# A change to a kernel

A Trainium2 kernel in raw Bass. Each change is traced through the code before it is run; then its result is given, and at the end why.

## The inputs

From the reference program:

~~~python
kernel_name = 'mk_adj_resnorm_d2_adj_r2_8bcbf5'
~~~

The reference program's inputs, by name, type and shape:

~~~text
x: float32 [512, 128]
adj: int32 [512, 512]
L0_gnn_edge_table: float32 [262144, 128]
L0_gnn_w_ih: float32 [384, 128]
L0_gnn_w_hh: float32 [384, 128]
L0_gnn_b_ih: float32 [384]
L0_gnn_b_hh: float32 [384]
L1_gnn_W: float32 [4, 128, 32]
L1_gnn_a: float32 [4, 64, 1]
~~~

## The kernel

This version passes the check below. Parts that the changes do not touch are left out, as marked.

~~~python
from contextlib import ExitStack
import concourse.bass as bass
from concourse import mybir
F32 = mybir.dt.float32
F16 = mybir.dt.float16
BF16 = mybir.dt.bfloat16
U32 = mybir.dt.uint32
I32 = mybir.dt.int32
ALU = mybir.AluOpType
ACT = mybir.ActivationFunctionType
P = 128
EPS = 1e-5
# ... lines 13 to 15 left out
CAP = 320
NC = 10
# ... lines 18 to 21 left out
def build_gnn(nc, x, adj, edge_table, w_ih, w_hh, b_ih, b_hh, w_gat, a_gat, out):
    N, H = x.shape
    Q = N // P
    NH, _, D = w_gat.shape
# ... lines 26 to 31 left out
    with ExitStack() as ctx:
        def sb(name, shape, dt=F32):
            return ctx.enter_context(nc.sbuf_tensor(name, shape, dt))
        def ps(name, shape, dt=F32):
            return ctx.enter_context(nc.psum_tensor(name, shape, dt))
        def sem(name):
            return ctx.enter_context(nc.semaphore(name))
# ... lines 39 to 44 left out
        wcc = sb("wcc", [P, H + 2 * NH])
# ... lines 46 to 49 left out
        ident = sb("ident", [P, P])
# ... lines 51 to 71 left out
        both = sb("both", [P, 2])
# ... lines 73 to 84 left out
        empty = sb("empty", [P, Q])
        erow = sb("erow", [1, Q, P])
# ... lines 87 to 99 left out
        mv = sb("mv", [P, Q, 2])
        epsv = sb("epsv", [P, Q])
        mhalf = sb("mhalf", [P, Q])
        rstd = sb("rstd", [P, Q])
        x1 = sb("x1", [P, Q, H])
# ... lines 105 to 117 stand in the diff
        z2 = sb("z2", [P, 8 * NH])
        zs = sb("zs", [P, 2, 2, NH])
        zmax_f = sb("zmax_f", [16, VS])
        zmax = sb("zmax", [16, VS])
        zd = sb("zd", [P, NC, NH])
        vals = sb("vals", [P, NC, HV])
        dinv = sb("dinv", [P, Q, NH])
        hp = sb("hp", [P, Q, H])
        y2 = sb("y2", [P, Q, H])
        out_sb = sb("out_sb", [P, Q, H])
# ... lines 128 to 137 left out
        vm = T_flat[:, 0:NH * N].rearrange("p (n j) -> p n j", n=NH)
        e_sb = T_flat[:, NH * N:2 * NH * N].rearrange("p (n j) -> p n j", n=NH)
        p_sb = prod_flat[:, 0:NH * N].rearrange("p (n j) -> p n j", n=NH)
        pT = prod_flat[:, NH * N:2 * NH * N].rearrange("p (n q i) -> p n q i", n=NH, q=Q)
        vmax = sb("vmax", [P, NH])
        m1 = sb("m1", [P, NH])
# ... lines 144 to 149 stand in the diff
        r_ps = tiles4[0]
        z_ps = tiles4[1]
        in_ps = tiles4[2]
        y_ps = tiles4[3]
        sel_bank = [bank[2], bank[3]]
        x_bank = [bank[4], bank[5]]
        base_bank = bank[5][:, 0:4]
        idx_bank = bank[7]
# ... lines 158 to 164 stand in the diff
        def rows_of(t):
            return rowhot[:, tile_at(t):tile_at(t) + CAP]
        def rows_at(c):
            first = tile_at(c // 2) + (0, P, 64, P + 64)[c % 4]
            return rowhot[:, first:first + P]
        def tail_rows(t):
            first = tile_at(t) + (2 * P, -64)[t % 2]
            return rowhot[:, first:first + P]
        def tail_slots(t):
            first = tile_at(t) + (2 * P, 0)[t % 2]
            return rowhot[:, first:first + 64]
        def slots_of(c):
            if c < 8:
                first = (c // 4) * 2 * CAP + (0, 1, 3, 4)[c % 4] * P
            else:
                first = (c - 8) * 2 * CAP + 2 * P
# ... lines 181 to 196 left out
        s_x = sem("s_x"); s_adj = [sem(f"s_adj{q}") for q in range(Q)]; s_whh = sem("s_whh"); s_wih = sem("s_wih")
        s_bias = sem("s_bias"); s_ac = sem("s_ac")
        s_c0 = sem("s_c0"); s_cmask = sem("s_cmask"); s_cid = sem("s_cid"); s_ctri = sem("s_ctri"); s_slotc = sem("s_slotc")
        s_cidx = sem("s_cidx"); s_rw0 = sem("s_rw0"); s_rw = sem("s_rw"); s_head = sem("s_head"); s_tw = sem("s_tw")
        s_ones = sem("s_ones"); s_gap = sem("s_gap"); s_toff = sem("s_toff"); s_pad = sem("s_pad")
        s_scan = sem("s_scan"); s_base = sem("s_base"); s_basec = sem("s_basec"); s_held = sem("s_held")
        s_pos = sem("s_pos"); s_row = sem("s_row"); s_sel = sem("s_sel"); s_col = sem("s_col")
        s_idxp = sem("s_idxp"); s_idx = sem("s_idx"); s_edge = [sem(f"s_edge{c}") for c in range(NC)]
        s_xhi = sem("s_xhi"); s_xres = sem("s_xres"); s_xmid = sem("s_xmid"); s_xlo = sem("s_xlo")
        s_xTp = sem("s_xTp"); s_xT = sem("s_xT"); s_hhp = sem("s_hhp"); s_hhT = sem("s_hhT"); s_ihp = sem("s_ihp")
        s_ihT = sem("s_ihT"); s_abd = sem("s_abd"); s_wap = sem("s_wap"); s_wa = sem("s_wa")
        s_sq = sem("s_sq"); s_totp = sem("s_totp"); s_flag = sem("s_flag"); s_emp = sem("s_emp"); s_erp = sem("s_erp")
        s_er = sem("s_er"); s_rrp = sem("s_rrp"); s_rr = sem("s_rr"); s_new = sem("s_new")
        s_xg = sem("s_xg"); s_xgc = sem("s_xgc"); s_ep = sem("s_ep"); s_agg = sem("s_agg"); s_aggT = sem("s_aggT")
        s_gr = sem("s_gr"); s_gn = sem("s_gn"); s_gz = sem("s_gz"); s_tr = sem("s_tr"); s_tz = sem("s_tz")
# ... lines 212 to 219 stand in the diff
        s_dv = sem("s_dv"); s_out = sem("s_out")
        s_T = [sem(f"s_T{b}") for b in range(NBUF)]; s_adjf = sem("s_adjf"); s_adjTp = sem("s_adjTp")
        s_adjT = sem("s_adjT"); s_prod = sem("s_prod"); s_acol = sem("s_acol"); s_dagg = sem("s_dagg")
        s_daggc = sem("s_daggc"); s_wide = sem("s_wide"); s_neg = sem("s_neg"); s_hc = sem("s_hc"); s_v = sem("s_v")
        s_e = sem("s_e"); s_p = sem("s_p"); s_pt = sem("s_pt"); s_ptc = sem("s_ptc"); s_att = sem("s_att")
        s_ri = sem("s_ri"); s_dd = sem("s_dd")
# ... lines 226 to 230 left out
        def _(sp):
            for q in range(2):
                sp.dma_start(adj_i[:, q], adj_v[:, q]).then_inc(s_adj[q], 16)
            sp.dma_start(x_il[:], x.rearrange("(p q) h -> p q h", q=Q)).then_inc(s_x, 16)
            for q in range(2, Q):
                sp.dma_start(adj_i[:, q], adj_v[:, q]).then_inc(s_adj[q], 16)
            sp.dma_start(whh_sb[:], w_hh.rearrange("(g p) h -> p g h", p=P)).then_inc(s_whh, 16)
            sp.dma_start(wih_sb[:], w_ih.rearrange("(g p) h -> p g h", p=P)).then_inc(s_wih, 16)
# ... lines 239 to 244 left out
            sp.wait_ge(s_flag, 1)
            sparse = sp.value_load(flag[0:1, 0:1], min_val=0, max_val=1)
            with sp.If(sparse == 0):
                for b in range(NBUF):
                    sp.dma_start(T_buf[:, b], T_v[b * G:(b + 1) * G].rearrange("i p f -> p i f")).then_inc(s_T[b], 16)
                with sp.Fori(0, NGROUP // NBUF - 1) as it:
                    for b in range(NBUF):
# ... lines 252 to 257 stand in the diff
            sp.wait_ge(s_out, 32)
        @block.gpsimd
        def _(pool):
# ... lines 261 to 278 left out
            nc.gpsimd.affine_select(out=headmask[:], in_=headmask[:], compare_op=ALU.is_ge, fill=0.0, base=0,
                                    pattern=[[-D, NH]], channel_multiplier=1).then_inc(s_cmask, 1)
# ... lines 281 to 284 left out
            nc.gpsimd.affine_select(out=headmask[:], in_=headmask[:], compare_op=ALU.is_ge, fill=0.0, base=D - 1,
                                    pattern=[[D, NH]], channel_multiplier=-1).then_inc(s_head, 1)
# ... lines 287 to 294 left out
            with pool.If(sparse == 0):
                pool.wait_ge(s_adjT, Q)
                with pool.Fori(0, NGROUP // 2) as it:
                    for par in range(2):
                        pool.wait_ge(s_dagg, it * 2 + AHEAD)
                        src = adjT.rearrange("p j (q i) -> p j q i", q=Q)[:, :, :, bass.ds(it * 2 + par, 1)]
                        nc.gpsimd.tensor_copy(acol[:, par].unsqueeze(3), src).then_inc(s_acol, 1)
            for g in range(2):
# ... lines 303 to 310 stand in the diff
                act.dma_start(bias_i[:], b_ih.rearrange("(g p) -> p g", p=P)).then_inc(s_bias, 16)
                act.dma_start(bias_h[:], b_hh.rearrange("(g p) -> p g", p=P)).then_inc(s_bias, 16)
            act.wait_ge(s_pad, 1)
            nc.scalar.activation(warm[:], warm[:], ACT.Tanh)
            act.wait_ge(s_x, 16)
            nc.scalar.copy(x3[:, 0], x_il[:]).then_inc(s_xhi, 1)
            act.wait_ge(s_xTp, 1)
            nc.scalar.copy(xT[:].rearrange("h t p -> h (t p)"), bank[6]).then_inc(s_xT, 1)
# ... lines 319 to 322 left out
            def keep_xr(k):
                act.wait_ge(s_xg, k + 1)
                n = 4 * P if len(XGROUP[k]) == 2 else 3 * P
                nc.scalar.copy(xr[:, k].rearrange("p f h -> p (f h)")[:, 0:n], x_bank[k % 2][:, 0:n]).then_inc(s_xgc, 1)
            act.wait_ge(s_hhp, 1)
            nc.scalar.copy(whhT[:].rearrange("h g p -> h (g p)"), bank[0][:, 0:3 * P]).then_inc(s_hhT, 1)
            act.wait_ge(s_xres, 1)
            nc.scalar.copy(x3[:, 1], xres[:]).then_inc(s_xmid, 1)
# ... lines 331 to 333 left out
            nc.scalar.copy(wT[:].rearrange("h g p -> h (g p)"), bank[1]).then_inc(s_ihT, 1)
# ... lines 335 to 337 left out
            nc.scalar.copy(wa, bank[1][:, 0:2 * NH]).then_inc(s_wa, 1)
# ... lines 339 to 345 left out
            def gates(g):
                ts = slice(2 * g, 2 * g + 2)
                act.wait_ge(s_gr, g + 1)
                nc.scalar.activation(g_r[:, ts], r_ps[:, ts], ACT.Tanh, bias=bias_rz[:, 0:1], scale=0.5).then_inc(s_tr, 1)
                act.wait_ge(s_gz, g + 1)
                nc.scalar.activation(g_z[:, ts], z_ps[:, ts], ACT.Tanh, bias=bias_rz[:, 1:2], scale=0.5).then_inc(s_tz, 1)
                act.wait_ge(s_npre, g + 1)
# ... lines 353 to 369 stand in the diff
                def keep_agg(g):
# ... lines 371 to 381 stand in the diff
                keep_xr(3)
                keep_xr(4)
# ... lines 384 to 403 stand in the diff
                    nc.scalar.copy(adjT[:, j], bank[4 + j % 2]).then_inc(s_adjT, 1)
                nc.scalar.copy(aggT[:, Q - 1, P - 1:P], ident[:, 0:1]).then_inc(s_daggc, AHEAD)
                with act.Fori(0, NGROUP // 2) as it:
                    for par in range(2):
                        act.wait_ge(s_dagg, it * 2 + par + 1 + AHEAD)
                        dst = aggT[:, :, bass.ds(it * 2 + par, 1)]
                        nc.scalar.copy(dst, bank[6 + par][:, 0:G].unsqueeze(2)).then_inc(s_daggc, 1)
                for g in range(2):
# ... lines 412 to 418 stand in the diff
                        nc.scalar.activation(p_sb[:, n], e_sb[:, n], ACT.Exp, bias=nmax[:, n:n + 1],
                                             accum_out=rsum[:, n:n + 1]).then_inc(s_p, 1)
        @block.tensor
        def _(pe):
# ... lines 423 to 488 left out
            def hidden(k, at):
                pe.wait_ge(s_xT, 1)
                pe.wait_ge(s_hhT, 1)
                return nc.tensor.matmul(at, whhT[:, k], xT[:].rearrange("h t p -> h (t p)"), start=True, stop=(k == 2),
                                        skip_group_check=True)
            def gates(g):
                agg = aggT[:, 2 * g:2 * g + 2].rearrange("h t p -> h (t p)")
                cols = slice(2 * g * P, (2 * g + 2) * P)
                nc.tensor.matmul(bank[0][:, cols], wT[:, 0], agg, start=False, stop=True, skip_group_check=True)\
                    .then_inc(s_gr, 1)
                pe.wait_ge(s_col, NC)
                nc.tensor.matmul(bank[2][:, cols], wT[:, 2], agg, start=True, stop=True, skip_group_check=True)\
                    .then_inc(s_gn, 1)
                nc.tensor.matmul(bank[1][:, cols], wT[:, 1], agg, start=False, stop=True, skip_group_check=True)\
                    .then_inc(s_gz, 1)
            def raw_x1(g):
                pe.wait_ge(s_yT, g + 1)
                if g == 1:
                    pe.wait_ge(s_x1, 2)
# ... lines 508 to 510 left out
            def project(g):
                pe.wait_ge(s_wcc, 1)
                for i in range(2):
                    mm = nc.tensor.matmul(proj_bank[g][:, i], yT[:, 2 * g + i], wcc[:], start=True, stop=True)
                mm.then_inc(s_proj, 1)
            def transpose_x1():
                pe.wait_ge(s_x1, Q)
# ... lines 518 to 529 stand in the diff
            base(0)
            select(0)
            select(1)
            pe.wait_ge(s_x, 16)
            for t in range(Q):
                mm = nc.tensor.transpose(bank[6][:, t * P:(t + 1) * P], x_il[:, t], ident[:])
# ... lines 536 to 553 left out
            nc.tensor.transpose(bank[1][:, 3 * P:4 * P], wcat[:, 0:H], ident[:]).then_inc(s_ihp, 1)
# ... lines 555 to 589 left out
            with pe.If(sparse == 1):
                def aggregate(g):
# ... lines 592 to 595 left out
                    first = True
                    for c in ORDER[5 * g:5 * g + 5]:
# ... lines 598 to 602 left out
                        else:
                            both_rT = xr[:, group_of(c), 1:3].rearrange("s t p -> s (t p)")
                            mm = nc.tensor.matmul(bank[6][:, 0:2 * P], eprod[:, c], both_rT, start=False, stop=False,
                                                  skip_group_check=True)
                        first = False
# ... lines 608 to 617 left out
                for t in range(Q):
                    first = 64 * (1 - t % 2)
                    mm = nc.tensor.matmul(bank[7][0:16, first:first + CAP], row_w[:, 16 * t:16 * t + 16], rows_of(t),
                                          start=(t == 0), stop=(t == Q - 1), skip_group_check=True)
                mm.then_inc(s_rrp, 1)
# ... lines 623 to 638 stand in the diff
                        pe.wait_ge(s_xgc, len(XGROUP))
                    for c in range(NC):
                        at = z_at(c)
                        for jb in range(2 * g, 2 * g + 2):
                            mm = nc.tensor.matmul(at, cols_at(jb, c), u3[:, jb, 0:NH].rearrange("p n k -> p (n k)"),
                                                  start=(g == 0 and c == 0 and jb == 0), stop=False, skip_group_check=True)
                        if 4 * g <= c < 4 * g + 4:
                            mm = nc.tensor.matmul(at, rows_at(c), u3[:, c // 2, NH:2 * NH].rearrange("p n k -> p (n k)"),
                                                  start=False, stop=False, skip_group_check=True)
                        if c == 8 + g:
                            for hf in range(2):
                                mm = nc.tensor.matmul(at, tail_rows(2 * g + hf),
                                                      u3[:, 2 * g + hf, NH:2 * NH].rearrange("p n k -> p (n k)"),
                                                      start=False, stop=False, skip_group_check=True)
                    if g == 1:
                        mm.then_inc(s_z, 1)
                def gather_h(g, s, chunks):
                    for c in chunks:
                        for jb in range(2 * g, 2 * g + 2):
                            mm = nc.tensor.matmul(hg_at(c), cols_at(jb, c), h3[:, s, jb],
# ... lines 659 to 687 stand in the diff
                for hf in range(2):
                    at = (2 * P + 64, 0)[hf]
# ... lines 690 to 716 stand in the diff
                mm.then_inc(s_num, 1)
            with pe.Else():
                pe.wait_ge(s_adjf, 1)
# ... lines 720 to 740 left out
                for g in range(2):
                    if g == 1:
                        pe.wait_ge(s_npre, 1)
                        pe.wait_ge(s_tz, 1)
                    gates(g)
                    raw_x1(g)
# ... lines 747 to 753 stand in the diff
                    mm = nc.tensor.matmul(bank[n], wa_wide[:, n], x1T,
                                          start=True, stop=True)
                mm.then_inc(s_v, 1)
                pe.wait_ge(s_x1n, 1)
# ... lines 758 to 771 left out
        def _(dve):
            chain = [0]
            def link(ins):
                chain[0] += 1
                ins.then_inc(s_dv, 1)
                dve.wait_ge(s_dv, chain[0])
            nc.vector.memset(upper16[:], 0.0).then_inc(s_c0, 1)
            nc.vector.memset(ident16[:], 0.0).then_inc(s_c0, 1)
            nc.vector.memset(ident[:], 0.0).then_inc(s_c0, 1)
            nc.vector.memset(headmask[:], 1.0).then_inc(s_c0, 1)
            nc.vector.memset(warm[:], 0.0).then_inc(s_pad, 1)
            nc.vector.memset(row_w[:], 0.0).then_inc(s_rw0, 1)
            nc.vector.memset(ones_f[:], 1.0).then_inc(s_ones, 1)
# ... lines 785 to 790 stand in the diff
            nc.vector.memset(margin[:, 2:3], -0.75)
            nc.vector.memset(meanrow[:, H:HV], 1.0)
# ... lines 793 to 797 left out
            for t in range(Q):
                part = slice(64 * (t % 2), 64 * (t % 2) + 64)
                nc.vector.memset(tile_off[part, t // 2:t // 2 + 1], float(N * t)).then_inc(s_toff, 1)
            dve.wait_ge(s_cid, 2)
            nc.vector.tensor_tensor(upto16[:], upper16[:], ident16[:], ALU.add).then_inc(s_tw, 1)
# ... lines 803 to 807 left out
            def keep_base(t):
                dve.wait_ge(s_base, t + 1)
                nc.vector.tensor_tensor(tot_in[:, 0:4, t], base_bank, margin[:], ALU.add).then_inc(s_basec, 1)
# ... lines 811 to 814 left out
            def positions(t):
# ... lines 816 to 819 left out
                nc.vector.scalar_tensor_tensor(posm[:, t % 2], prefix[:, t], tot_in[:, 1, t:t + 1], adj_i[:, t],
                                               ALU.add, ALU.mult).then_inc(s_pos, 1)
# ... lines 822 to 824 left out
            def col_onehot(k):
# ... lines 826 to 833 left out
                nc.vector.tensor_tensor(colhot[:, :, slots_of(c)], src.rearrange("p (j s) -> p j s", j=Q),
                                        want.unsqueeze(1).broadcast_to([P, Q, P]), ALU.is_equal).then_inc(s_col, 1)
# ... lines 836 to 859 left out
            nc.vector.tensor_tensor(xres[:], x_il[:], x3[:, 0], ALU.subtract).then_inc(s_xres, 1)
# ... lines 861 to 871 left out
            nc.vector.tensor_tensor(x3[:, 2], xres[:], x3[:, 1], ALU.subtract).then_inc(s_xlo, 1)
# ... lines 873 to 876 left out
            nc.vector.tensor_scalar(a_bd[:, 1], headmask[:], a_col[:, 1:2], None, ALU.mult).then_inc(s_abd, 1)
# ... lines 878 to 887 left out
            nc.vector.tensor_scalar(empty[:], tot_in[:, 3], 0.0, None, ALU.is_equal).then_inc(s_emp, 1)
# ... lines 889 to 893 left out
            nc.vector.tensor_tensor(wcc[:], wcat[:], bank[1][:, 0:H + 2 * NH], ALU.subtract).then_inc(s_wcc, 1)
# ... lines 895 to 897 left out
            nc.vector.scalar_tensor_tensor(flag[:], most[:], float(CAP), same[:], ALU.is_le, ALU.mult).then_inc(s_flag, 1)
            dve.wait_ge(s_bias, 32)
            link(nc.vector.tensor_tensor(bias_rz[:], bias_i[:, 0:2], bias_h[:, 0:2], ALU.add))
            nc.vector.tensor_scalar(bias_rz[:], bias_rz[:], 0.5, None, ALU.mult).then_inc(s_brz, 1)
            def gated(g):
                ts = slice(2 * g, 2 * g + 2)
                dve.wait_ge(s_tr, g + 1)
# ... lines 905 to 907 left out
                nc.vector.scalar_tensor_tensor(g_n[:, ts], g_t[:, ts], 0.5, in_ps[:, ts], ALU.mult, ALU.add)\
                    .then_inc(s_npre, 1)
            def mixed(g, link):
                ts = slice(2 * g, 2 * g + 2)
                dve.wait_ge(s_tz, g + 1)
# ... lines 913 to 915 left out
                nc.vector.tensor_tensor(yT[:, ts], g_t2[:, ts], g_t[:, ts], ALU.subtract).then_inc(s_yT, 1)
            def moments(g, link):
                dve.wait_ge(s_yp, g + 1)
                for t in range(2 * g, 2 * g + 2):
                    ins = nc.vector.bn_stats(st6[:, t, 0], y_ps[:, t])
                link(ins)
                for t in range(2 * g, 2 * g + 2):
                    ins = nc.vector.bn_aggr(mv[:, t], st6[:, t, 0:1])
                link(ins)
                nc.vector.tensor_scalar(epsv[:, 2 * g:2 * g + 2], mv[:, 2 * g:2 * g + 2, 1], 4 * EPS, None, ALU.add)\
                    .then_inc(s_var, 1)
            def keep_u(g):
                ts = slice(2 * g, 2 * g + 2)
                dve.wait_ge(s_proj, g + 1)
                dve.wait_ge(s_rstd, g + 1)
                nc.vector.tensor_tensor(u_sb[:, ts], proj_bank[g][:, :, H:H + 2 * NH],
                                        rstd[:, ts].unsqueeze(2).broadcast_to([P, 2, 2 * NH]), ALU.mult).then_inc(s_u, 1)
            def normalise(g):
# ... lines 934 to 958 stand in the diff
            with dve.If(sparse == 1):
                def product(k):
                    c = ORDER[k]
                    dve.wait_ge(s_xgc, group_of(c) + 1)
                    dve.wait_ge(s_edge[c], 16)
                    nc.vector.tensor_tensor(eprod[:, c], edge[:, c], xg_at(c), ALU.mult).then_inc(s_ep, 1)
# ... lines 965 to 986 stand in the diff
                product(5)
# ... lines 988 to 1011 stand in the diff
                nc.vector.scalar_tensor_tensor(z2[:].rearrange("p (c n) -> p c n", n=NH), z_sb[:, 0:8], SLOPE, z_sb[:, 0:8],
                                               ALU.mult, ALU.max)
                for hf in range(2):
                    part = slice(64 * hf, 64 * hf + 64)
# ... lines 1016 to 1022 stand in the diff
                    .then_inc(s_zf, 1)
                dve.wait_ge(s_zf, 1)
                nc.vector.tensor_tensor_scan(zmax[:, ::-1], newrow[:, VS:0:-1], zmax_f[:, ::-1], 0.0, ALU.add, ALU.max)\
                    .then_inc(s_zm, 1)
                dve.wait_ge(s_mT, 1)
                nc.vector.tensor_tensor(zd[:, 0:8].rearrange("p (t k) n -> p k t n", k=2),
                                        z2[:].rearrange("p (k t n) -> p k t n", k=2, t=Q),
                                        z_bank[:, 0:32].rearrange("p (k t n) -> p k t n", k=2, t=Q), ALU.subtract)
                for hf in range(2):
                    part = slice(64 * hf, 64 * hf + 64)
                    ins = nc.vector.tensor_tensor(zd[part, 8:NC], zs[part, :, hf],
                                                  z_bank[part, 32:48].rearrange("p (g k n) -> p g k n", g=2, k=2)[:, :, hf],
                                                  ALU.subtract)
                ins.then_inc(s_zd, 1)
                dve.wait_ge(s_pe, 1)
                for b, cs in enumerate((slice(0, 4), slice(8, 10), slice(4, 8))):
                    dve.wait_ge(s_hg, b + 1)
                    n = cs.stop - cs.start
                    nc.vector.tensor_tensor(vals[:, cs, 0:H].rearrange("p c (n d) -> p c n d", n=NH),
                                            (bank[0], bank[7], bank[1])[b][:, 0:n * P]
                                            .rearrange("p (c n d) -> p c n d", c=n, n=NH),
                                            vals[:, cs, H:HV].unsqueeze(3).broadcast_to([P, n, NH, D]), ALU.mult)\
                        .then_inc(s_vals, 1)
# ... lines 1046 to 1067 stand in the diff
                dve.wait_ge(s_wa, 1)
                nc.vector.tensor_copy(wa_wide[:], wcat[:, H:H + NH].unsqueeze(2).broadcast_to([P, NH, P])).then_inc(s_wide, 1)
                nc.vector.tensor_scalar(negm.rearrange("p q (j s) -> p q j s", j=Q),
                                        adj_i[:].rearrange("p q (s j) -> p q j s", j=Q), 0.0, NEG, ALU.is_le, ALU.mult)\
                    .then_inc(s_neg, 1)
                with dve.Fori(0, NGROUP // NBUF) as it:
                    for b in range(NBUF):
# ... lines 1075 to 1077 left out
                        nc.vector.tensor_tensor(prod[:, b % 2], T_buf[:, b], xb, ALU.mult).then_inc(s_prod, 1)
# ... lines 1079 to 1084 left out
                dve.wait_ge(s_u, 2)
                dve.wait_ge(s_v, 1)
                with dve.Fori(0, Q) as t:
                    at = [0]
                    per = 5 + NH
                    def tlink(ins):
                        at[0] += 1
                        ins.then_inc(s_dd, 1)
                        dve.wait_ge(s_dd, t * per + at[0])
                    u_t = u_sb[:, bass.ds(t, 1), NH:2 * NH].rearrange("p a n -> p (a n)")
                    for n in range(NH):
                        ins = nc.vector.tensor_tensor(vm[:, n], bank[n],
# ... lines 1097 to 1107 left out
                    for n in range(NH):
                        dve.wait_ge(s_pt, t * NH + n + 1)
                        nc.vector.tensor_copy(pT[:, n], tiles4[4 + n % 2]).then_inc(s_ptc, 1)
                    dve.wait_ge(s_p, t * NH + NH)
                    nc.vector.reciprocal(rinv[:], rsum[:]).then_inc(s_ri, 1)
                    dve.wait_ge(s_ri, t + 1)
                    dve.wait_ge(s_att, t + 1)
# ... lines 1115 to 1124 stand in the diff
    import numpy as _np
    import concourse.bacc as _bacc
    from concourse import mybir as _mybir
# ... lines 1128 to 1138 left out
~~~

## The check

Each version is built for the chip and then run in the instruction-level simulator with its race detector on. The run must end, and the outputs must be finite and agree with the reference within bounds. A version can fail by a data race, a semaphore race, a deadlock, NaN or inf, wrong values, a read of memory that it has not written, or a refusal by the build. The simulator fills memory that was never written with NaN and refuses most reads of bytes that still belong to an earlier tile.

## Change 1, to the kernel above

~~~diff
--- before.py
+++ after.py
@@ -105,13 +105,11 @@
         x1T_nat = sb("x1T", [P, P, Q])
         x1T = x1T_nat[:].rearrange("h p t -> h t p")
         x1n = sb("x1n", [P, Q, H])
-        x1sum = sb("x1sum", [P, 1])
+        part512 = sb("part512", [P, 1], BF16)
         meanrow = sb("meanrow", [1, HV])
-        u_sb = sb("u_sb", [P, Q, 2 * NH])
-        ures = sb("ures", [P, Q, 2 * NH])
-        u3 = sb("u3", [P, Q, 2 * NH, 3], BF16)
-        h3 = sb("h3", [P, 3, Q, H], BF16)
-        hres = sb("hres", [P, Q, H])
+        u_parts = sb("u_parts", [P, Q, 2 * NH, 3])
+        u_sb = u_parts[:, :, :, 0]
+        h_parts = sb("h_parts", [P, 3, Q, H])
         rrow = sb("rrow", [16, VS + 2])
         newrow = sb("newrow", [16, VS + 1])
         z_sb = sb("z_sb", [P, NC, NH])
@@ -144,6 +142,10 @@
         nmax = sb("nmax", [P, NH])
         rsum = sb("rsum", [P, NH])
         rinv = sb("rinv", [P, NH])
+        def upper_half(ap):
+            return ap.bitcast(BF16)[:, 1::2]
+        u3 = upper_half(u_parts[:].rearrange("p t n k -> p (t n k)")).rearrange("p (t n k) -> p t n k", t=Q, k=3)
+        h3 = upper_half(h_parts[:].rearrange("p s t h -> p (s t h)")).rearrange("p (s t h) -> p s t h", s=3, t=Q)
         wa = wcat[:, H:H + 2 * NH]
         bank = [ps(f"bank{k}", [P, 512])[:] for k in range(8)]
         tiles4 = [b.rearrange("p (t h) -> p t h", t=4) for b in bank]
@@ -158,7 +160,7 @@
         proj_bank = [bank[5 + g][:, 0:2 * (H + 2 * NH)].rearrange("p (t f) -> p t f", t=2) for g in range(2)]
         z_bank = bank[4]
         zT_bank = bank[2][0:16, :]
-        mean_bank = bank[6][0:1, 0:H]
+        mean_bank = bank[5][0:1, 0:H]
         num_bank = [bank[k][:, 0:2 * HV].rearrange("p (t f) -> p t f", t=2) for k in (2, 3)]
         def tile_at(t):
             return (t // 2) * PAIRW + (0, CAP + 64)[t % 2]
@@ -212,8 +214,8 @@
         s_npre = sem("s_npre"); s_tn = sem("s_tn"); s_var = sem("s_var"); s_rstd = sem("s_rstd"); s_x1 = sem("s_x1"); s_yT = sem("s_yT"); s_yp = sem("s_yp"); s_hnp = sem("s_hnp"); s_hn = sem("s_hn"); s_brz = sem("s_brz")
         s_cmp = sem("s_cmp"); s_wcc = sem("s_wcc")
         s_x1Tp = sem("s_x1Tp"); s_x1T = sem("s_x1T"); s_proj = sem("s_proj"); s_u = sem("s_u"); s_u3 = sem("s_u3")
-        s_hhi = sem("s_hhi"); s_hres = sem("s_hres"); s_hmid = sem("s_hmid"); s_hlo = sem("s_hlo")
-        s_meanp = sem("s_meanp"); s_mean = sem("s_mean"); s_x1np = sem("s_x1np"); s_x1n = sem("s_x1n")
+        s_h = sem("s_h"); s_hres = sem("s_hres"); s_hlo = sem("s_hlo")
+        s_meanp = sem("s_meanp"); s_mean = sem("s_mean"); s_x1n = sem("s_x1n")
         s_z = sem("s_z"); s_zr = sem("s_zr"); s_zs = sem("s_zs"); s_zT = sem("s_zT"); s_zf = sem("s_zf"); s_zm = sem("s_zm")
         s_mT = sem("s_mT"); s_zd = sem("s_zd"); s_pe = sem("s_pe"); s_hg = sem("s_hg"); s_vals = sem("s_vals")
         s_num = sem("s_num"); s_rcp = sem("s_rcp"); s_hp = sem("s_hp"); s_y = sem("s_y"); s_o = sem("s_o")
@@ -252,6 +254,9 @@
                         sp.wait_ge(s_prod, it * NBUF + b + 1)
                         src = T_v[bass.ds((it * NBUF + b + NBUF) * G, G)].rearrange("i p f -> p i f")
                         sp.dma_start(T_buf[:, b], src).then_inc(s_T[b], 16)
+            sp.wait_ge(s_x1, Q)
+            for n in range(Q):
+                sp.dma_start(x1n[:, n], x1[n * P // Q:(n + 1) * P // Q]).then_inc(s_x1n, 16)
             for k in range(2):
                 sp.wait_ge(s_o, 2 * k + 2)
                 sp.dma_start(out_v[:, 2 * k:2 * k + 2], out_sb[:, 2 * k:2 * k + 2]).then_inc(s_out, 16)
@@ -303,8 +308,10 @@
                 pool.wait_ge(s_var, g + 1)
                 nc.gpsimd.tensor_tensor(rstd[:, 2 * g:2 * g + 2], epsv[:, 2 * g:2 * g + 2], mhalf[:, 0:2], ALU.pow)\
                     .then_inc(s_rstd, 1)
-            pool.wait_ge(s_var, 3)
-            nc.gpsimd.tensor_tensor(rstd[:], epsv[:], mhalf[:], ALU.pow).then_inc(s_rstd, 1)
+            for k in range(2):
+                pool.wait_ge(s_var, 3 + k)
+                nc.gpsimd.tensor_tensor(rstd[:, 2 * k:2 * k + 2], epsv[:, 2 * k:2 * k + 2], mhalf[:, 0:2], ALU.pow)\
+                    .then_inc(s_rstd, 1)
         @block.scalar
         def _(act):
             with nc.allow_non_contiguous_dma(reason="768 biases"):
@@ -353,17 +360,14 @@
                 nc.scalar.activation(g_n[:, ts], g_n[:, ts], ACT.Tanh, bias=bias_i[:, 2:3]).then_inc(s_tn, 1)
             def scaled_h(g, dst, done):
                 act.wait_ge(s_proj, g + 1)
-                act.wait_ge(s_u, g + 1)
+                act.wait_ge(s_rstd, g + 1)
                 for i in range(2):
                     t = 2 * g + i
                     ins = nc.scalar.activation(dst[:, t], proj_bank[g][:, i, 0:H], ACT.Copy, scale=rstd[:, t:t + 1])
                 ins.then_inc(done, 1)
             def keep_x1T():
                 act.wait_ge(s_x1Tp, 1)
-                nc.scalar.activation(x1T, tiles4[3], ACT.Identity, accum_out=x1sum[:]).then_inc(s_x1T, 1)
-            def keep_x1n():
-                act.wait_ge(s_x1np, 1)
-                nc.scalar.copy(x1n[:].rearrange("p n h -> p (n h)"), bank[5]).then_inc(s_x1n, 1)
+                nc.scalar.copy(x1T, tiles4[3]).then_inc(s_x1T, 1)
             act.wait_ge(s_flag, 1)
             sparse = act.value_load(flag[0:1, 0:1], min_val=0, max_val=1)
             with act.If(sparse == 1):
@@ -371,11 +375,6 @@
                     act.wait_ge(s_agg, g + 1)
                     nc.scalar.copy(aggT[:, 2 * g:2 * g + 2].rearrange("h t p -> h (t p)"), bank[6][:, 0:2 * P])\
                         .then_inc(s_aggT, 1)
-                def split_hi(g):
-                    scaled_h(g, h3[:, 0], s_hhi)
-                def split_mid(g):
-                    act.wait_ge(s_hres, g + 1)
-                    nc.scalar.copy(h3[:, 1, 2 * g:2 * g + 2], hres[:, 2 * g:2 * g + 2]).then_inc(s_hmid, 1)
                 keep_xr(2)
                 keep_agg(0)
                 gates(0)
@@ -384,20 +383,16 @@
                 keep_xr(5)
                 act.wait_ge(s_rrp, 1)
                 nc.scalar.copy(rrow[:, 1:VS + 1], bank[7][0:16, 0:VS]).then_inc(s_rr, 1)
-                split_hi(0)
-                keep_agg(1)
-                split_mid(0)
-                gates(1)
                 act.wait_ge(s_erp, 1)
                 nc.scalar.copy(erow[:].rearrange("a q p -> a (q p)"), bank[7][0:1, :]).then_inc(s_er, 1)
-                split_hi(1)
-                split_mid(1)
-                keep_x1T()
+                scaled_h(0, h_parts[:, 0], s_h)
+                keep_agg(1)
+                gates(1)
+                scaled_h(1, h_parts[:, 0], s_h)
                 act.wait_ge(s_meanp, 1)
-                nc.scalar.mul(meanrow[:, 0:H], mean_bank, 1.0 / N).then_inc(s_mean, 1)
+                nc.scalar.copy(meanrow[:, 0:H], mean_bank).then_inc(s_mean, 1)
                 act.wait_ge(s_zd, 1)
                 nc.scalar.activation(vals[:, :, H:HV], zd[:], ACT.Exp).then_inc(s_pe, 1)
-                keep_x1n()
             with act.Else():
                 for j in range(Q):
                     act.wait_ge(s_adjTp, j + 1)
@@ -412,7 +407,6 @@
                     gates(g)
                     scaled_h(g, h_sb, s_hc)
                 keep_x1T()
-                keep_x1n()
                 with act.Fori(0, Q) as t:
                     for n in range(NH):
                         act.wait_ge(s_e, t * NH + n + 1)
@@ -518,12 +512,6 @@
                 for t in range(Q):
                     mm = nc.tensor.transpose(tiles4[3][:, t], x1[:, t], ident[:])
                 mm.then_inc(s_x1Tp, 1)
-            def natural_x1():
-                pe.wait_ge(s_x1T, 1)
-                view = x1T_nat[:].rearrange("h p t -> h (p t)")
-                for n in range(Q):
-                    mm = nc.tensor.transpose(bank[5][:, n * P:(n + 1) * P], view[:, n * P:(n + 1) * P], ident[:])
-                mm.then_inc(s_x1np, 1)
             pe.wait_ge(s_ctri, 1)
             pe.wait_ge(s_cid, 2)
             pe.wait_ge(s_tw, 1)
@@ -623,16 +611,16 @@
                 raw_x1(0)
                 pe.wait_ge(s_xgc, len(XGROUP))
                 project(0)
+                pe.wait_ge(s_emp, 1)
+                pe.wait_ge(s_rr, 1)
+                for t in range(Q):
+                    mm = nc.tensor.transpose(bank[7][0:1, t * P:(t + 1) * P], empty[:, t:t + 1], ident[:])
+                mm.then_inc(s_erp, 1)
                 aggregate(1)
                 pe.wait_ge(s_aggT, 2)
                 pe.wait_ge(s_npre, 1)
                 pe.wait_ge(s_tz, 1)
                 gates(1)
-                pe.wait_ge(s_emp, 1)
-                pe.wait_ge(s_rr, 1)
-                for t in range(Q):
-                    mm = nc.tensor.transpose(bank[7][0:1, t * P:(t + 1) * P], empty[:, t:t + 1], ident[:])
-                mm.then_inc(s_erp, 1)
                 def edge_logits(g):
                     pe.wait_ge(s_u3, g + 1)
                     if g == 0:
@@ -659,29 +647,43 @@
                                                   start=(g == 0 and s == 0 and c % 4 == 0 and jb == 0), stop=False,
                                                   skip_group_check=True)
                     return mm
-                pe.wait_ge(s_hhi, 1)
+                def add_mean(g):
+                    for t in range(2 * g, 2 * g + 2):
+                        for s in range(3):
+                            mm = nc.tensor.matmul(mean_bank, part512[:], h3[:, s, t], start=(t == 0 and s == 0),
+                                                  stop=(t == Q - 1 and s == 2), skip_group_check=True)
+                    return mm
+                pe.wait_ge(s_h, 1)
                 pe.wait_ge(s_er, 1)
-                pe.wait_ge(s_tz, 2)
-                pe.wait_ge(s_npre, 2)
-                gather_h(0, 0, range(NC))
+                gather_h(0, 0, (8, 9))
+                pe.wait_ge(s_tr, 2)
+                gather_h(0, 0, range(4))
+                pe.wait_ge(s_hres, 1)
+                gather_h(0, 1, (8, 9, 0, 1, 2, 3))
                 raw_x1(1)
                 project(1)
-                edge_logits(0)
-                pe.wait_ge(s_hmid, 1)
-                gather_h(0, 1, range(NC))
-                edge_logits(1)
+                pe.wait_ge(s_tz, 2)
+                gather_h(0, 0, range(4, 8))
+                gather_h(0, 1, range(4, 8))
                 pe.wait_ge(s_hlo, 1)
                 gather_h(0, 2, range(NC))
+                edge_logits(0)
+                add_mean(0)
+                edge_logits(1)
+                pe.wait_ge(s_h, 2)
+                gather_h(1, 0, range(NC))
+                pe.wait_ge(s_npre, 2)
                 pe.wait_ge(s_zs, 1)
                 for k in range(2):
                     nc.tensor.transpose(zT_bank[:, (1 + k) * P:(2 + k) * P], z2[:, 16 * k:16 * k + 16], ident[:])
                 for k in (0, 3):
                     mm = nc.tensor.transpose(zT_bank[:, k * P:(k + 1) * P], zs[:].rearrange("p g k n -> p (g k n)"), ident[:])
                 mm.then_inc(s_zT, 1)
-                pe.wait_ge(s_hmid, 2)
-                for s in range(2):
-                    gather_h(1, s, range(NC))
-                transpose_x1()
+                pe.wait_ge(s_hres, 2)
+                gather_h(1, 1, range(NC))
+                pe.wait_ge(s_hlo, 2)
+                gather_h(1, 2, range(4)).then_inc(s_hg, 1)
+                gather_h(1, 2, (8, 9)).then_inc(s_hg, 1)
                 pe.wait_ge(s_zm, 1)
                 for k in range(2):
                     nc.tensor.transpose(z_bank[:, 16 * k:16 * k + 16], zmax[:, 64 + k * P:64 + (k + 1) * P], ident[0:16, 0:16])
@@ -690,27 +692,27 @@
                     mm = nc.tensor.matmul(z_bank[64 * hf:64 * hf + 64, 32:48], zmax[:, at:at + 64], ident[0:16, 0:16],
                                           start=True, stop=True)
                 mm.then_inc(s_mT, 1)
-                pe.wait_ge(s_hlo, 2)
-                for chunks in (range(4), range(8, NC), range(4, 8)):
-                    gather_h(1, 2, chunks).then_inc(s_hg, 1)
-                natural_x1()
-                nc.tensor.matmul(mean_bank, x1sum[:], wcc[:, 0:H], start=True, stop=True).then_inc(s_meanp, 1)
-                pe.wait_ge(s_mean, 1)
-                pe.wait_ge(s_zf, 1)
-                for t in range(Q):
-                    nc.tensor.matmul(num_bank[t // 2][:, t % 2], erow[:, t], meanrow[:], start=(t % 2 == 0), stop=False,
-                                     skip_group_check=True)
-                def scatter(c, t):
+                gather_h(1, 2, range(4, 8)).then_inc(s_hg, 1)
+                add_mean(1).then_inc(s_meanp, 1)
+                def scatter(c, t, first=False):
                     return nc.tensor.matmul(num_bank[t // 2][:, t % 2], rT_at(c, t), vals[:, c],
-                                            start=False, stop=False, skip_group_check=True)
+                                            start=first, stop=False, skip_group_check=True)
+                def spread_mean(g):
+                    for t in range(2 * g, 2 * g + 2):
+                        mm = nc.tensor.matmul(num_bank[g][:, t % 2], erow[:, t], meanrow[:],
+                                              start=False, stop=False, skip_group_check=True)
+                    return mm
                 pe.wait_ge(s_vals, 1)
                 for c in range(4):
-                    scatter(c, c // 2)
+                    scatter(c, c // 2, c == 0)
+                pe.wait_ge(s_mean, 1)
+                spread_mean(0)
                 pe.wait_ge(s_vals, 2)
                 scatter(8, 0)
                 scatter(8, 1).then_inc(s_num, 1)
-                scatter(9, 2)
+                scatter(9, 2, True)
                 scatter(9, 3)
+                spread_mean(1)
                 pe.wait_ge(s_vals, 3)
                 for c in range(4, 8):
                     mm = scatter(c, c // 2)
@@ -747,7 +749,6 @@
                     project(g)
                 transpose_x1()
                 pe.wait_ge(s_hc, 2)
-                natural_x1()
                 pe.wait_ge(s_wide, 1)
                 pe.wait_ge(s_tz, 2)
                 for n in range(NH):
@@ -785,6 +786,7 @@
             nc.vector.memset(ones_adj[:], 1.0).then_inc(s_ones, 1)
             nc.vector.memset(part128[:], 1.0 / P).then_inc(s_ones, 1)
             nc.vector.memset(mhalf[:], -0.5)
+            nc.vector.memset(part512[:], 1.0 / N)
             nc.vector.memset(margin[:, 1:2], 0.0)
             nc.vector.memset(margin[:, 3:4], 0.0)
             nc.vector.memset(margin[:, 0:1], -0.25)
@@ -934,25 +936,26 @@
                 for t in range(2 * g, 2 * g + 2):
                     nc.vector.tensor_scalar(x1[:, t], y_ps[:, t], mv[:, t, 0:1], rstd[:, t:t + 1], ALU.subtract, ALU.mult)\
                         .then_inc(s_x1, 1)
-            def residual(ts):
-                n = ts.stop - ts.start
-                return nc.vector.tensor_tensor(y2[:].rearrange("p n (q d) -> p n q d", q=Q)[:, :, ts],
-                                               x1n[:].rearrange("p n (q d) -> p n q d", q=Q)[:, :, ts],
-                                               hp[:, ts].rearrange("p q (n d) -> p n q d", n=NH), ALU.add)
-            def final_stats(half, count):
-                for n in range(Q):
-                    for f in range(half, half + count):
+            def residual(ts, ns):
+                return nc.vector.tensor_tensor(y2[:, ns].rearrange("p n (q d) -> p n q d", q=Q)[:, :, ts],
+                                               x1n[:, ns].rearrange("p n (q d) -> p n q d", q=Q)[:, :, ts],
+                                               hp[:, ts].rearrange("p q (n d) -> p n q d", n=NH)[:, ns], ALU.add)
+            def final_stats(halves, ns):
+                for n in range(ns.start, ns.stop):
+                    for f in halves:
                         ins = nc.vector.bn_stats(st6[:, n, f], y2[:, n, f * H // 2:(f + 1) * H // 2])
                 return ins
-            def finish(link):
-                for n in range(Q):
+            def final_var(ns, link):
+                for n in range(ns.start, ns.stop):
                     ins = nc.vector.bn_aggr(mv[:, n], st6[:, n])
                 link(ins)
-                nc.vector.tensor_scalar(epsv[:], mv[:, :, 1], EPS, None, ALU.add).then_inc(s_var, 1)
-                dve.wait_ge(s_rstd, 3)
-                for n in range(Q):
-                    nc.vector.tensor_scalar(out_sb[:, n], y2[:, n], mv[:, n, 0:1], rstd[:, n:n + 1],
-                                            ALU.subtract, ALU.mult).then_inc(s_o, 1)
+                nc.vector.tensor_scalar(epsv[:, ns], mv[:, ns, 1], EPS, None, ALU.add).then_inc(s_var, 1)
+            def finish():
+                for k in range(2):
+                    dve.wait_ge(s_rstd, 3 + k)
+                    for n in (2 * k, 2 * k + 1):
+                        nc.vector.tensor_scalar(out_sb[:, n], y2[:, n], mv[:, n, 0:1], rstd[:, n:n + 1],
+                                                ALU.subtract, ALU.mult).then_inc(s_o, 1)
             dve.wait_ge(s_flag, 1)
             sparse = dve.value_load(flag[0:1, 0:1], min_val=0, max_val=1)
             before = chain[0]
@@ -965,22 +968,15 @@
                 def split_u(g):
                     ts = slice(2 * g, 2 * g + 2)
                     dve.wait_ge(s_u, g + 1)
-                    link(nc.vector.tensor_copy(u3[:, ts, :, 0], u_sb[:, ts]))
-                    nc.vector.tensor_tensor(ures[:, ts], u_sb[:, ts], u3[:, ts, :, 0], ALU.subtract)
-                    link(nc.vector.tensor_tensor(u3[:, ts, :, 1], u_sb[:, ts], u3[:, ts, :, 0], ALU.subtract))
-                    nc.vector.tensor_tensor(u3[:, ts, :, 2], ures[:, ts], u3[:, ts, :, 1], ALU.subtract).then_inc(s_u3, 1)
-                def split_h_res(g):
+                    link(nc.vector.tensor_tensor(u_parts[:, ts, :, 1], u_sb[:, ts], u3[:, ts, :, 0], ALU.subtract))
+                    nc.vector.tensor_tensor(u_parts[:, ts, :, 2], u_parts[:, ts, :, 1], u3[:, ts, :, 1], ALU.subtract)\
+                        .then_inc(s_u3, 1)
+                def split_h(g):
                     ts = slice(2 * g, 2 * g + 2)
-                    dve.wait_ge(s_hhi, g + 1)
-                    for i in range(2):
-                        t = 2 * g + i
-                        ins = nc.vector.scalar_tensor_tensor(hres[:, t], proj_bank[g][:, i, 0:H], rstd[:, t:t + 1], h3[:, 0, t],
-                                                             ALU.mult, ALU.subtract)
-                    ins.then_inc(s_hres, 1)
-                def split_h_lo(g):
-                    ts = slice(2 * g, 2 * g + 2)
-                    dve.wait_ge(s_hmid, g + 1)
-                    nc.vector.tensor_tensor(h3[:, 2, ts], hres[:, ts], h3[:, 1, ts], ALU.subtract).then_inc(s_hlo, 1)
+                    dve.wait_ge(s_h, g + 1)
+                    nc.vector.tensor_tensor(h_parts[:, 1, ts], h_parts[:, 0, ts], h3[:, 0, ts], ALU.subtract).then_inc(s_hres, 1)
+                    dve.wait_ge(s_hres, g + 1)
+                    nc.vector.tensor_tensor(h_parts[:, 2, ts], h_parts[:, 1, ts], h3[:, 1, ts], ALU.subtract).then_inc(s_hlo, 1)
                 for k in range(5):
                     product(k)
                 gated(0)
@@ -988,24 +984,22 @@
                 product(6)
                 mixed(0, link)
                 product(7)
+                product(8)
+                product(9)
                 moments(0, link)
-                product(8)
-                keep_u(0)
-                normalise(0)
-                product(9)
-                split_h_res(0)
                 dve.wait_ge(s_rr, 1)
                 link(nc.vector.tensor_tensor(newrow[:], rrow[:, 1:VS + 2], rrow[:, 0:VS + 1], ALU.not_equal))
                 nc.vector.tensor_scalar(newrow[:], newrow[:], NEG, None, ALU.mult).then_inc(s_new, 1)
+                keep_u(0)
+                split_u(0)
+                split_h(0)
                 gated(1)
-                split_u(0)
+                normalise(0)
                 mixed(1, link)
-                split_h_lo(0)
                 moments(1, link)
                 keep_u(1)
                 split_u(1)
-                split_h_res(1)
-                normalise(1)
+                split_h(1)
                 dve.wait_ge(s_z, 1)
                 link(nc.vector.tensor_reduce(z_sb[:], z_bank[:, 0:NC * 3 * NH].rearrange("p (c n k) -> p c n k", c=NC, n=NH),
                                              AX, ALU.add))
@@ -1016,7 +1010,7 @@
                     ins = nc.vector.scalar_tensor_tensor(zs[part, :, hf], z_sb[part, 8:NC], SLOPE, z_sb[part, 8:NC],
                                                          ALU.mult, ALU.max)
                 ins.then_inc(s_zs, 1)
-                split_h_lo(1)
+                normalise(1)
                 dve.wait_ge(s_new, 1)
                 dve.wait_ge(s_zT, 1)
                 nc.vector.tensor_tensor_scan(zmax_f[:], newrow[:, 0:VS], zT_bank[:, V0:V0 + VS], 0.0, ALU.add, ALU.max)\
@@ -1046,22 +1040,26 @@
                 def reciprocals(k):
                     dve.wait_ge(s_num, k + 1)
                     return nc.vector.reciprocal(dinv[:, 2 * k:2 * k + 2], num_bank[k][:, :, H:HV])
-                def divide(k):
-                    return nc.vector.tensor_tensor(hp[:, 2 * k:2 * k + 2].rearrange("p q (n d) -> p q n d", n=NH),
-                                                   num_bank[k][:, :, 0:H].rearrange("p q (n d) -> p q n d", n=NH),
-                                                   dinv[:, 2 * k:2 * k + 2].unsqueeze(3).broadcast_to([P, 2, NH, D]),
+                def divide(k, ns):
+                    heads = ns.stop - ns.start
+                    return nc.vector.tensor_tensor(hp[:, 2 * k:2 * k + 2].rearrange("p q (n d) -> p q n d", n=NH)[:, :, ns],
+                                                   num_bank[k][:, :, 0:H].rearrange("p q (n d) -> p q n d", n=NH)[:, :, ns],
+                                                   dinv[:, 2 * k:2 * k + 2, ns].unsqueeze(3).broadcast_to([P, 2, heads, D]),
                                                    ALU.mult)
                 link(reciprocals(0))
-                link(divide(0))
-                dve.wait_ge(s_x1n, 1)
-                link(residual(slice(0, 2)))
+                link(divide(0, slice(0, NH)))
+                dve.wait_ge(s_x1n, 16 * Q)
+                link(residual(slice(0, 2), slice(0, NH)))
                 reciprocals(1).then_inc(s_rcp, 1)
-                final_stats(0, 1)
+                final_stats((0,), slice(0, NH))
                 dve.wait_ge(s_rcp, 1)
-                link(divide(1))
-                link(residual(slice(2, 4)))
-                link(final_stats(1, 1))
-                finish(link)
+                for k in range(2):
+                    ns = slice(2 * k, 2 * k + 2)
+                    link(divide(1, ns))
+                    link(residual(slice(2, 4), ns))
+                    link(final_stats((1,), ns))
+                    final_var(ns, link)
+                finish()
             with dve.Else():
                 chain[0] = before
                 nc.vector.tensor_copy(adj_f, adj_i[:]).then_inc(s_adjf, 1)
@@ -1115,10 +1113,12 @@
                     tlink(nc.vector.tensor_tensor(hp[:, bass.ds(t, 1)].rearrange("p a (n d) -> p (a n) d", n=NH),
                                                   bank[7][:, 0:H].rearrange("p (n d) -> p n d", n=NH),
                                                   rinv[:].unsqueeze(2).broadcast_to([P, NH, D]), ALU.mult))
-                dve.wait_ge(s_x1n, 1)
-                link(residual(slice(0, Q)))
-                link(final_stats(0, 2))
-                finish(link)
+                dve.wait_ge(s_x1n, 16 * Q)
+                link(residual(slice(0, Q), slice(0, NH)))
+                link(final_stats((0, 1), slice(0, NH)))
+                for k in range(2):
+                    final_var(slice(2 * k, 2 * k + 2), link)
+                finish()
 _INS = ["x", "adj", "L0_gnn_edge_table", "L0_gnn_w_ih", "L0_gnn_w_hh", "L0_gnn_b_ih", "L0_gnn_b_hh",
         "L1_gnn_W", "L1_gnn_a"]
 def kernel(**inputs):
~~~

### Trace

1. Hunks in order.
- Buffers: drops x1sum, ures, hres and the packed bf16 u3/h3. Adds part512, u_parts and h_parts, with u3/h3 as strided bf16 views of them.
- mean_bank moves from bank 6 to bank 5.
- Semaphores: s_h is new; s_hhi, s_hmid and s_x1np go.
- SP: four DMAs x1→x1n, each +16 on s_x1n.
- Pool: the final rstd is done in two halves (s_var 3, 4).
- ACT: scaled_h waits s_rstd in place of s_u; keep_x1n and the splits go; the order changes.
- PE: natural_x1 goes; add_mean and spread_mean arrive; gathers and scatters are reordered.
- DVE: truncating splits, reordered phases, halved final stages, and s_x1n waited at 16*Q.

2. Views. `ap.bitcast(BF16)[:, 1::2]` takes the high half of each little-endian fp32 word, so u3[...,0] is u truncated to 8 significant bits. `u_sb - u3[...,0]` is exact and leaves at most 16 bits. The next truncation leaves at most 8, which the third upper half holds whole. For u3 the strides are k 2 and n 6 bf16 elements, so "p n k -> p (n k)" merges. For h3, h has stride 2. As moving operands these views are bf16 in SBUF at 2-byte aligned addresses, which is legal. Values stay right.

3. Who writes the parts? Part 0 of u comes from keep_u (s_u), and split_u waits s_u. Part 1 is linked before part 2 is computed, then s_u3 is raised. Part 0 of h comes from ACT (s_h), part 1 raises s_hres, part 2 raises s_hlo. PE waits s_h 1, s_hres 1 and s_hlo 1 before s=0,1,2 of g=0, and values 2 of the same for g=1. All three are covered.

4. x1n. Before, column p*4+t = n*128+i went to x1n[i,n]. Now x1[32n:32n+32] is [32,4,128] flattened in order (p,t,h), and x1n[:, n] is [128,128]. Row i gets p=32n+i//4, t=i%4, which is the same mapping. For n=3 the source is partitions 96..127. Each side has 16384 elements, and both partition dims are dim 0. Whether the builder accepts unequal shapes of equal count is not printed. SP waits s_x1 4, which normalise raises once per t. DVE waits 64 = 4*16, the full count the Trainium skill's DMA page requires.

5. Sparse deadlock question.
- ACT: rrow copy (s_rr), erow (s_er), scaled_h(0), keep_agg(1), gates(1), scaled_h(1).
- PE: project(0), empty transposes after s_rr, aggregate(1), gates(1).
- DVE: moments(0), newrow after s_rr, keep_u(0), split_h(0) after s_h 1, gated(1).

s_h 1 needs s_proj 1, s_rstd 1 and s_erp 1, all raised without DVE's gated(1). gates(1) on PE needs s_aggT 2, which ACT gives after scaled_h(0), plus the g=0 values of s_npre and s_tz. raw_x1(1) needs s_x1 2 and s_yT 2; DVE reaches normalise(0) and mixed(1) after s_tr 2. Later, s_z precedes s_zs, then zT, zm, mT and zd. ACT sits on s_meanp before Exp, but PE raises it after its waits on s_hlo 2 and s_zm 1, and none of PE's waits before it needs Exp. No cycle.

6. Gather banks. Bank 7 is written for c=8,9 after s_er 1, so erow is out. The c=8 matmul carries start. Bank 0 waits s_tr 2, with start at c=0. Bank 1 waits s_tz 2, with start at c=4. Inside each bank the start chunk still comes first, so no later start clears a partial sum. s_hg order is banks 0, 7, 1, matching DVE's `(bank[0], bank[7], bank[1])[b]`.

7. mean_bank in bank 5. add_mean(0) comes after s_h 1 and s_hlo 1, so ACT's read and DVE's keep_u(0) are both past. Its start is only at t=0,s=0; add_mean(1) continues the sum and no other write to bank 5 intervenes. 1/512 is exact in bf16. part512's memset precedes s_hlo on DVE, whose queue is strict FIFO by the TensorE page. The 1/N factor moved from ACT into the weight. Right.

8. num_bank. scatter(0,0,True) clears bank 2, and zT_bank's scan reads are over by s_vals 1. The other t=0/1 writes use start=False, so clear bits overwrite and set bits add. spread_mean(0) follows s_mean and precedes scatter(8,1), which raises s_num. scatter(9,2,True) opens bank 3. Its last reader, normalise(1), precedes s_vals on DVE. DVE reads bank 2 at s_num 1 while PE writes bank 3. Closed.

9. scaled_h. Both `act.wait_ge(s_rstd, g + 1)` and DVE's keep_u wait the same s_rstd and read proj_bank[g]: bank 5 for g=0, bank 6 for g=1. For g=1 both can be parked and start together. The Trainium skill's PSUM page says two engines reading one bank × quadrant collide on silicon. The bytes are only read by both, so this is no ordinary race; whether the simulator's detector flags two reads is not settled by the printed lines. It stays open as a real hardware hazard.

10. Final stages. residual(0:2, all heads) writes columns 0:64, and stats half 0 reads them after the link. For k=0: divide(1, 0:2), residual, stats half 1 and bn_aggr are each linked; epsv[:,0:2] then gives s_var 3 and rstd 0:2. k=1 gives s_var 4. Pool overwrites rstd 0:2 after ACT's reads, since DVE waited s_h 1 and 2 earlier. finish waits 3 then 4, and s_o reaches 2 then 4 for SP. Correct.

11. Dense branch. natural_x1 held `pe.wait_ge(s_x1T, 1)`. After the removal PE runs transpose_x1, waits s_hc 2, s_wide and s_tz 2, then `matmul(bank[n], wa_wide[:, n], x1T)`. ACT raises s_hc in scaled_h before keep_x1T, so nothing printed orders x1T's write before this read. n=3 also writes bank 3, which keep_x1T reads. `pe.wait_ge(s_x1n, 1)` now sees four DMAs' partial increments. The else path is therefore broken. It runs only if flag is 0, that is, if the `most <= CAP` or `same` test fails. The inputs' density is left out, while the CAP=320 and NC=10 layout is built around a sparse draw.

12. SBUF growth: added 6144+384+2, removed 3072+2048+192+128+128+4, under 1 KiB net. The total cannot be formed.

13. Weighing. The taken sparse path traces clean on data, counts and banks. The first risk is a race in the Else branch if the inputs reach it, then the read/read bank overlap of step 9, then the DMA shape acceptance. The riskiest new access on the sparse path is x1n by DMA, closed by `dve.wait_ge(s_x1n, 16 * Q)`. A pass is forecast, on the expectation that the checked draw takes the sparse branch.

Verdict before the run: it passes the check (chance of passing: 63 in 100).

### Result

The version failed with a data race.

~~~text
PsumBankConflict: PSUM bank conflict (core 0): Activation READ(bank5) and the earlier DVE READ(bank5) both use PSUM bank 5, partitions 0-31, and nothing orders them: the earlier instruction is DVE instruction #99 and engine Activation is only synchronized with DVE instructions through #96.
Prior Instruction I-1430 : DVE TensorTensor wait:S[s_rstd]>=1 out=[dt.float32@u_parts_set:[[96, 128], [3, 16]]] in=[dt.float32@bank5_set+128:[[512, 128], [136, 2], [1, 8]], dt.float32@rstd_set:[[4, 128], [1, 2], [0, 8]]] op=AluOpType.mult  update:S[s_u]++1
Current Instruction I-297 : ACT Activation wait:S[s_rstd]>=1 out=[dt.float32@h_parts_set:[[1536, 128], [1, 128]]] in=[dt.float32@bank5_set:[[512, 128], [1, 128]], 0, dt.float32@rstd_set:[[4, 128], [1, 1]], 0] func=ActivationFunctionType.Copy 
~~~

## Trying a fix

Step 9 found it: `scaled_h`'s Activation and `keep_u`'s TensorTensor both wait S[s_rstd]>=1 and read bank5; Activation is synchronized only through DVE #96, not #99. ACT must again wait `s_u`. Step 11's lost dense order, also on bank 3, needs `s_x1T` and the full `s_x1n`.

~~~diff
--- before.py
+++ after.py
@@ -361,5 +361,5 @@
             def scaled_h(g, dst, done):
                 act.wait_ge(s_proj, g + 1)
-                act.wait_ge(s_rstd, g + 1)
+                act.wait_ge(s_u, g + 1)
                 for i in range(2):
                     t = 2 * g + i
@@ -750,4 +750,5 @@
                 transpose_x1()
                 pe.wait_ge(s_hc, 2)
+                pe.wait_ge(s_x1T, 1)
                 pe.wait_ge(s_wide, 1)
                 pe.wait_ge(s_tz, 2)
@@ -756,5 +757,5 @@
                                           start=True, stop=True)
                 mm.then_inc(s_v, 1)
-                pe.wait_ge(s_x1n, 1)
+                pe.wait_ge(s_x1n, 16 * Q)
                 with pe.Fori(0, Q) as t:
                     for n in range(NH):
~~~

`keep_u(g)` raises `s_u` after its bank read and after `s_rstd`, so `scaled_h(g)` is ordered behind both for banks 5 and 6. DVE calls `keep_u(g)` before `split_h(g)` waits `s_h`, so no cycle forms. The dense waits have printed producers and add no allocation. The remaining risk is a later bank or semaphore conflict in the reordered sparse path that this stop hid, or one resting on left-out lines. Chance of passing: 77 in 100.

The patched version passed the check.

The run confirms that waiting on `s_u` removes the reported conflict on the sparse path; the patched version was not run on a chip. It cures the fault and gives up the overlap of ACT's read with `keep_u`. The two Else hunks were not exercised, so they are not proven. "needs" is too strong for "the full `s_x1n`": no printed PE line reads `x1n`, so what that wait guards is not shown.

## Why change 1 failed

The Trainium skill's page on PSUM decides it: two engines must not be in one bank × quadrant together, reads against reads included, and disjoint columns do not help. Before the change `scaled_h` waited on `s_u`, which `keep_u` raises when its read completes; with both waiting on `s_rstd`, nothing orders the two reads.

A chip would be harmed too whenever the reads overlap: that page reports `PSUM_COLLISION` and mostly wrong read data for ScalarE-read with VectorE-read.

The trace in hindsight. Step 9 found the removed order but left it open: "whether the simulator's detector flags two reads is not settled by the printed lines". The check's text lists a data race and does not name a bank conflict, but the page cited in that step includes reads against reads, and that was reason enough to forecast a failure. Step 13 then demoted it below the Else branch and wrote that the sparse path "traces clean on data, counts and banks", against step 9. Step 9 also singled out g=1 and bank 6; the reported pair is g=0.

Step 11 is a separate matter. The patched version puts PE's Else read behind `s_x1T` and raises its `s_x1n` wait to the full count. The ACT instruction reported in the first run writes `h_parts`, which only the sparse branch passes to `scaled_h` (Else passes `h_sb`), so the drawn inputs take the sparse branch and the pass says nothing of Else.

To carry over. When a change swaps the semaphore that an engine's PSUM access waits on, list every access by another engine to the same bank and 32-partition quadrant that the old semaphore had ordered, even reads of other columns, and check that some wait still orders each.
